# A change to a kernel

A Trainium2 kernel in Tile for eight cores. Each change is traced through the code before it is run; then its result is given, and at the end why.

## The inputs

From the reference program:

~~~python
kernel_name = 'mk_prb_d2_jaxref_r8_f4cc2d'
~~~

The reference program's inputs, by name, type and shape, before any split over the cores:

~~~text
L0_attn_hidden_states: bfloat16 [1, 1024, 512]
L0_attn_q_a_w: bfloat16 [512, 192]
L0_attn_q_a_norm_w: bfloat16 [192]
L0_attn_q_b_w: bfloat16 [192, 6144]
L0_attn_kv_a_w: bfloat16 [512, 128]
L0_attn_kv_a_norm_w: bfloat16 [64]
L0_attn_kv_b_w: bfloat16 [64, 8192]
L0_attn_o_w: bfloat16 [4096, 512]
L0_attn_idx_wq_w: bfloat16 [512, 2048]
L0_attn_idx_wk_w: bfloat16 [512, 128]
L0_attn_idx_weights_w: bfloat16 [512, 16]
L0_ffn_w1: bfloat16 [1376, 512]
L0_ffn_w3: bfloat16 [1376, 512]
L0_ffn_w2: bfloat16 [512, 1376]
L0_ffn_lora_A1: bfloat16 [16, 512]
L0_ffn_lora_B1: bfloat16 [1376, 16]
L0_ffn_lora_A3: bfloat16 [16, 512]
L0_ffn_lora_B3: bfloat16 [1376, 16]
L0_ffn_lora_A2: bfloat16 [16, 1376]
L0_ffn_lora_B2: bfloat16 [512, 16]
L1_attn_Wq: bfloat16 [512, 512]
L1_attn_Wkv: bfloat16 [512, 256]
L1_attn_Wo: bfloat16 [512, 512]
L1_attn_bo: bfloat16 [512]
L1_ffn_inter_w: bfloat16 [512, 2048]
L1_ffn_inter_b: bfloat16 [2048]
L1_ffn_output_w: bfloat16 [2048, 512]
L1_ffn_output_b: bfloat16 [512]
~~~

## The kernel

This version passes the check below.

~~~python
from statistics import NormalDist
import ml_dtypes
import numpy as np
import concourse.bass as bass
from concourse import mybir
BF = mybir.dt.bfloat16
F32 = mybir.dt.float32
H16 = mybir.dt.float16
A = mybir.AluOpType
AF = mybir.ActivationFunctionType
AX = mybir.AxisListType
ALL = ("core_a", "core_b", "hbm")
RG = [list(range(8))]
NI = 5
WIN = 20.0
Q0 = [0, 16, 32, 48, 64, 64, 96, 96]
CH = [(0,), (1,), (2,), (3,), (4, 5), (6, 7)]
def input_shard_spec():
    return {
        "L0_attn_q_b_w": (None, ALL),
        "L0_attn_kv_b_w": (None, ALL),
        "L0_attn_o_w": (ALL, None),
        "L0_ffn_w1": (ALL, None),
        "L0_ffn_w3": (ALL, None),
        "L0_ffn_w2": (ALL, None),
        "L0_ffn_lora_B1": (ALL, None),
        "L0_ffn_lora_B3": (ALL, None),
        "L0_ffn_lora_B2": (ALL, None),
    }
def _tables():
    p = np.arange(128)
    bft = np.zeros((8, 128, 1024 + 16 + 128), np.float32)
    f32t = np.zeros((8, 128, 160), np.float32)
    nd = NormalDist()
    inv = 1.0 / 10000.0 ** (np.arange(0, 64, 2, dtype=np.float32) / 64)
    for c in range(8):
        pos = 128 * (p // 16) + 16 * c + p % 16
        k = np.arange(1024)
        bft[c, :, 0:1024] = np.where(k[None, :] <= pos[:, None], 0.0, -1e30)
        bft[c, :, 1024:1040] = (p[:, None] <= 16 * c + np.arange(16)[None, :]).astype(np.float32)
        ang = pos[:, None].astype(np.float32) * inv[None, :].astype(np.float32)
        cs, sn = np.cos(ang), np.sin(ang)
        tab = np.concatenate([cs, cs, -sn, sn], 1)
        bft[c, :, 1040:1168] = tab
        f32t[c, :, 0:128] = tab
        for i in range(128):
            n = float(max(pos[i] + 1, 129))
            z = nd.inv_cdf(1.0 - min(127.5 / n, 0.97))
            f32t[c, i, 128] = 1.0 / (128.0 * (i // 16 + 1))
            f32t[c, i, 129] = z
            f32t[c, i, 130] = 1.0 / (n * nd.pdf(z))
        f32t[c, :, 131:131 + NI + 1] = WIN * 2.0 ** -np.arange(0, NI + 1)
        f32t[c, :, 140:148] = np.arange(8)
    n8 = np.arange(128)
    mg = np.zeros((128, 16, 32), np.float32)
    for g in range(16):
        for q in range(32):
            mg[:, g, q] = (q == 8 * (g % 4) + n8 % 8)
    cb = np.concatenate([np.eye(128, dtype=np.float32), mg.reshape(128, 512)], 1)
    b16 = ml_dtypes.bfloat16
    return bft.astype(b16), f32t, cb.astype(b16)
def kernel(tc, ins, outs):
    nc = tc.nc
    PE, V, S, G, SY = nc.tensor, nc.vector, nc.scalar, nc.gpsimd, nc.sync
    out = outs[0]
    bft_np, f32t_np, cb_np = _tables()
    d_bft = nc.inline_tensor(bft_np, name="tab_bf")
    d_f32 = nc.inline_tensor(f32t_np, name="tab_f32")
    d_cb = nc.inline_tensor(cb_np, name="tab_c")
    def I(n):
        return ins[n][tuple(slice(None) for _ in ins[n].shape)]
    with tc.sbuf_pool(name="sb", bufs=1) as sb, tc.psum_pool(name="pS", bufs=2) as pS, tc.psum_pool(name="pA", bufs=4) as pA, tc.manual_schedule():
        TAGS = {"wiq": "big", "evo": "big", "wf2": "big", "ew13": "big2", "wf1": "big2", "eq0": "e8a", "wo1": "e8a", "eq1": "e8b", "wqP": "e8b",
                "QT": "e8c", "eO": "e8c", "qpe": "f4a", "eB": "f4a", "q1": "f4b", "KV1": "f4b", "q2": "f4c", "V1": "f4c", "iqT": "P2", "hT": "wp",
                "w13": "f4e", "OT": "f4e", "mw13": "f3a", "gl": "f3a", "lA2": "f3b", "gT": "f3b", "jf": "f4g", "QT1": "f4g", "ixs": "f4h", "O1T": "f4h", "O1": "w2", "mB": "ikrow", "O0": "f4g",
                "sl1": "w2", "mw2": "kb", "bi": "wo0", "bo2": "kb", "wkv1": "lA", "bft": "f5", "wq1": "f5", "ixb": "f2a", "x1": "f2a", "jb": "f2b", "mask": "f2b",
                "xn": "f1a", "x2": "f1a", "mq0": "f1b", "xn1": "f1b", "mq1": "f1c", "x1T": "f1c"}
        def t(shape, dt, name, tag=None, bufs=None):
            kw = {}
            tag = tag or TAGS.get(name)
            if tag:
                kw["tag"] = tag
            if bufs:
                kw["bufs"] = bufs
            return sb.tile(shape, dt, name=name, **kw)
        def psA(name="psa"):
            return pA.tile([128, 512], F32, name=name, tag="a")
        def psS(name="pss"):
            return pS.tile([128, 2, 512], F32, name=name, tag="s")
        def cpy(e, o, i):
            if e is S:
                S.activation(o, i, AF.Copy)
            else:
                e.tensor_copy(o, i)
        pid = SY.partition_id()
        xo = t([128, 512], BF, "xo")
        xsrc = I("L0_attn_hidden_states")[0].rearrange("(m c t) d -> c m t d", m=8, c=8)
        SY.dma_start(out=xo[:], in_=xsrc[bass.ds(pid, 1)])
        cb = t([128, 640], BF, "cb")
        S.dma_start(out=cb[:], in_=d_cb[:, :])
        ident = cb[:, 0:128]
        wp = t([128, 4, 448], BF, "wp")
        wiw = t([128, 4, 16], BF, "wiw")
        eps = t([128, 1], F32, "eps")
        V.memset(eps[:], 1e-5)
        dum = t([128, 1], F32, "dum")
        S.activation(dum[:], eps[:], AF.Sqrt)
        S.dma_start(out=wp[:, :, 128:256], in_=I("L0_attn_idx_wk_w").rearrange("(k p) n -> p k n", p=128))
        SY.dma_start(out=wp[:, :, 0:128], in_=I("L0_attn_kv_a_w").rearrange("(k p) n -> p k n", p=128))
        S.dma_start(out=wiw[:], in_=I("L0_attn_idx_weights_w").rearrange("(k p) n -> p k n", p=128))
        SY.dma_start(out=wp[:, :, 256:448], in_=I("L0_attn_q_a_w").rearrange("(k p) n -> p k n", p=128))
        f32t = t([128, 160], F32, "f32t")
        SY.dma_start(out=f32t[:], in_=d_f32[:, :, :][bass.ds(pid, 1)])
        w13 = t([128, 2, 2, 512], BF, "w13")
        lA = t([16, 2, 512], BF, "lA")
        lB = t([128, 2, 2, 16], BF, "lB")
        for i, n in enumerate(["L0_ffn_w1", "L0_ffn_w3"]):
            SY.dma_start(out=w13[:, i, 0, :], in_=I(n)[0:128, :])
            SY.dma_start(out=w13[0:44, i, 1, :], in_=I(n)[128:172, :])
        for i in range(2):
            S.dma_start(out=lA[:, i, :], in_=I("L0_ffn_lora_A%d" % (1 + 2 * i)))
            S.dma_start(out=lB[:, i, 0, :], in_=I("L0_ffn_lora_B%d" % (1 + 2 * i))[0:128, :])
            S.dma_start(out=lB[0:44, i, 1, :], in_=I("L0_ffn_lora_B%d" % (1 + 2 * i))[128:172, :])
        lA2 = t([16, 1376], BF, "lA2")
        lB2 = t([64, 16], BF, "lB2")
        S.dma_start(out=lA2[:], in_=I("L0_ffn_lora_A2"))
        S.dma_start(out=lB2[:], in_=I("L0_ffn_lora_B2"))
        wiq = t([128, 4, 2048], BF, "wiq")
        wiqs = I("L0_attn_idx_wq_w").rearrange("(k p) n -> p k n", p=128)
        for b in range(4):
            SY.dma_start(out=wiq[:, :, 512 * b:512 * b + 512], in_=wiqs[:, :, 512 * b:512 * b + 512])
        qb0 = t([128, 768], BF, "qb0")
        qb1 = t([64, 768], BF, "qb1")
        kb = t([64, 1024], BF, "kb")
        nq0 = t([128, 1], BF, "nq0")
        nq1 = t([64, 1], BF, "nq1")
        nkv = t([64, 1], BF, "nkv")
        G.dma_start(out=qb0[:], in_=I("L0_attn_q_b_w")[0:128, :])
        G.dma_start(out=qb1[:], in_=I("L0_attn_q_b_w")[128:192, :])
        G.dma_start(out=kb[:], in_=I("L0_attn_kv_b_w"))
        G.dma_start(out=nq0[:], in_=I("L0_attn_q_a_norm_w")[0:128].unsqueeze(1))
        G.dma_start(out=nq1[:], in_=I("L0_attn_q_a_norm_w")[128:192].unsqueeze(1))
        G.dma_start(out=nkv[:], in_=I("L0_attn_kv_a_norm_w").unsqueeze(1))
        bft = t([128, 1168], BF, "bft")
        SY.dma_start(out=bft[:], in_=d_bft[:, :, :][bass.ds(pid, 1)])
        cbias = bft[:, 0:1024]
        wo0 = t([128, 4, 512], BF, "wo0")
        SY.dma_start(out=wo0[:], in_=I("L0_attn_o_w").rearrange("(h p) n -> p h n", p=128))
        w2 = t([64, 1376], BF, "w2")
        SY.dma_start(out=w2[:], in_=I("L0_ffn_w2"))
        ones = t([128, 128], BF, "ones")
        G.memset(ones[:], 1.0)
        cap = t([128, 1], F32, "cap")
        G.memset(cap[:], 3e38)
        G.memset(cap[0:16, :], -1e29)
        dmk = t([128, 32], BF, "dmk")
        G.memset(dmk[:, 0:16], 0.0)
        wie = t([128, 4, 16, 8], BF, "wie")
        G.tensor_copy(wie[:].rearrange("p k n e -> p (k n) e"), wiw[:].rearrange("p k n -> p (k n)").unsqueeze(2).broadcast_to([128, 64, 8]))
        G.tensor_scalar(kb[:], kb[:], nkv[:], None, A.mult)
        G.tensor_scalar(qb0[:], qb0[:], nq0[:], None, A.mult)
        G.tensor_scalar(qb1[:], qb1[:], nq1[:], None, A.mult)
        def allgather(dst, src, stream):
            with tc.collective(replica_groups=RG, shared_outs=[dst], sems=1, stream=stream) as cc:
                (rs,) = cc.sems
                inc = cc.remote_dma_broadcast_einops(dst, src, remote_sem=rs, repeat="R p f -> S p R f")
                cc.wait_inc(rs, inc, acquire=[dst])
        def ln_stats(x, tag):
            st = t([128, 6], F32, "st" + tag)
            mv = t([128, 2], F32, "mv" + tag)
            r = t([128, 2], F32, "r" + tag)
            V.bn_stats(st[:], x)
            V.bn_aggr(mv[:], st[:])
            S.activation(r[:, 0:1], mv[:, 1:2], AF.Sqrt, bias=eps[:])
            V.reciprocal(r[:, 1:2], r[:, 0:1])
            return mv[:, 0:1], r[:, 1:2]
        def rms(x, n, tag):
            j = t([128, n], BF, "rj" + tag)
            r = t([128, 3], F32, "rr" + tag)
            S.activation(j[:], x, AF.Square, accum_out=r[:, 0:1])
            S.activation(r[:, 1:2], r[:, 0:1], AF.Sqrt, scale=1.0 / n, bias=eps[:])
            V.reciprocal(r[:, 2:3], r[:, 1:2])
            return r[:, 2:3]
        def transpose4(src, dst, e=V):
            ps = psA()
            for k in range(4):
                PE.matmul(ps[:, 128 * k:128 * k + 128], lhsT=src[:, 128 * k:128 * k + 128], rhs=ident, start=True, stop=True)
            cpy(e, dst[:].rearrange("p k q -> p (k q)"), ps[:])
        warm = t([128, 512], BF, "warm", tag="f2b")
        V.memset(warm[:], 0.0)
        pw = psS()
        for i in range(21):
            PE.matmul(pw[:, 0, :], lhsT=warm[:, 0:128], rhs=warm[:], start=True, stop=True)
        mu, rstd = ln_stats(xo[:], "0")
        xf = t([128, 512], F32, "xf", tag="f4a")
        xn = t([128, 512], H16, "xn")
        xnl = t([128, 512], H16, "xnl", tag="f4b")
        V.tensor_scalar(xf[:], xo[:], mu, rstd, A.subtract, A.mult)
        S.activation(xn[:], xf[:], AF.Copy)
        V.tensor_tensor(xnl[:], xf[:], xn[:], A.subtract)
        xnT = t([128, 4, 128], H16, "xnT")
        xlT = t([128, 4, 128], H16, "xlT", tag="f4c")
        transpose4(xn, xnT, S)
        transpose4(xnl, xlT, V)
        pp = psA("pp")
        for k in range(4):
            PE.matmul(pp[:, 0:448], lhsT=xnT[:, k, :], rhs=wp[:, k, :], start=k == 0, stop=k == 3, skip_group_check=True)
        for k in range(4):
            PE.matmul(pp[:, 128:256], lhsT=xlT[:, k, :], rhs=wp[:, k, 128:256], start=False, stop=k == 3, skip_group_check=True)
        krow = t([128, 128], H16, "krow")
        ikrow = t([128, 2, 128], H16, "ikrow")
        kr = rms(pp[:, 0:64], 64, "k")
        V.tensor_copy(ikrow[:, 0], pp[:, 128:256])
        V.tensor_tensor(ikrow[:, 1], pp[:, 128:256], ikrow[:, 0], A.subtract)
        kview = pp[:, 64:128].rearrange("p (i two) -> p two i", two=2)
        C2 = f32t[:, 0:64].rearrange("p (two i) -> p two i", two=2)
        S2 = f32t[:, 64:128].rearrange("p (two i) -> p two i", two=2)
        kt = t([128, 2, 2, 32], F32, "kt")
        V.tensor_tensor(kt[:, 0], kview, C2, A.mult)
        V.tensor_tensor(kt[:, 1, 0], kview[:, 1], S2[:, 0], A.mult)
        V.tensor_tensor(kt[:, 1, 1], kview[:, 0], S2[:, 1], A.mult)
        V.tensor_tensor(krow[:, 64:128].rearrange("p (two i) -> p two i", two=2), kt[:, 0], kt[:, 1], A.add)
        V.tensor_scalar(krow[:, 0:64], pp[:, 0:64], kr, None, A.mult)
        qr_ = rms(pp[:, 256:448], 192, "q")
        qn = t([128, 192], H16, "qn")
        V.tensor_scalar(qn[:], pp[:, 256:448], qr_, None, A.mult)
        iqT = t([128, 2, 16, 16, 8], H16, "iqT")
        def iq_head(hq):
            ps = psA()
            for hh in range(4):
                h = 4 * hq + hh
                for k in range(4):
                    for i, xx in enumerate((xnT, xlT)):
                        PE.matmul(ps[:, 128 * hh:128 * hh + 128], lhsT=wiq[:, k, 128 * h:128 * h + 128], rhs=xx[:, k, :], start=k + i == 0, stop=k + i == 4)
            return ps
        def iq_evac(hq, ps):
            pv = ps[:].rearrange("p (h g e) -> p g h e", h=4, e=8)
            hs = slice(4 * hq, 4 * hq + 4)
            S.activation(iqT[:, 0, :, hs, :], pv, AF.Copy)
            V.tensor_tensor(iqT[:, 1, :, hs, :], pv, iqT[:, 0, :, hs, :], A.subtract)
        lBT = t([16, 2, 172], BF, "lBT")
        lB2T = t([16, 64], BF, "lB2T")
        ps = psA()
        for i in range(2):
            PE.matmul(ps[0:16, 172 * i:172 * i + 128], lhsT=lB[:, i, 0, :], rhs=ident, start=True, stop=True)
            PE.matmul(ps[0:16, 172 * i + 128:172 * i + 172], lhsT=lB[0:44, i, 1, :], rhs=ident[0:44, 0:44], start=True, stop=True)
        PE.matmul(ps[0:16, 344:408], lhsT=lB2[:], rhs=ident[0:64, 0:64], start=True, stop=True)
        S.activation(lBT[:].rearrange("p a b -> p (a b)"), ps[0:16, 0:344], AF.Copy, scale=2.0)
        S.activation(lB2T[:], ps[0:16, 344:408], AF.Copy, scale=2.0)
        mw13 = t([128, 2, 4, 172], H16, "mw13")
        for i in range(2):
            for kp in range(2):
                ps = psA()
                for kk in range(2):
                    k = 2 * kp + kk
                    o = 172 * kk
                    ks = slice(128 * k, 128 * k + 128)
                    PE.matmul(ps[:, o:o + 172], lhsT=lA[:, i, ks], rhs=lBT[:, i, :], start=True, stop=False, skip_group_check=True)
                    PE.matmul(ps[:, o:o + 128], lhsT=w13[:, i, 0, ks], rhs=ident, start=False, stop=True, skip_group_check=True)
                    PE.matmul(ps[:, o + 128:o + 172], lhsT=w13[0:44, i, 1, ks], rhs=ident[0:44, 0:44], start=False, stop=True, skip_group_check=True)
                cpy(V if kp else S, mw13[:, i, 2 * kp:2 * kp + 2, :].rearrange("p k o -> p (k o)"), ps[:, 0:344])
        ps = psA()
        PE.matmul(ps[:, 0:128], lhsT=krow[:], rhs=ident, start=True, stop=True)
        for i in range(2):
            PE.matmul(ps[:, 128 + 128 * i:256 + 128 * i], lhsT=ikrow[:, i], rhs=ident, start=True, stop=True)
        mA = t([128, 384], H16, "mA")
        V.tensor_copy(mA[:], ps[:, 0:384])
        eA = t([128, 8, 384], H16, "eA")
        allgather(eA[:], mA[:], "A")
        ew13 = t([128, 8, 2, 4, 172], H16, "ew13")
        allgather(ew13[:].rearrange("p r a b c -> p r (a b c)"), mw13[:].rearrange("p a b c -> p (a b c)"), "W13")
        p0 = iq_head(0)
        iq_evac(0, p0)
        ps = psA()
        PE.matmul(ps[:, 0:128], lhsT=qn[:, 0:128], rhs=ident, start=True, stop=True)
        PE.matmul(ps[0:64, 128:256], lhsT=qn[:, 128:192], rhs=ident, start=True, stop=True)
        qlT0 = t([128, 128], H16, "qlT0")
        qlT1 = t([64, 128], H16, "qlT1")
        S.activation(qlT0[:], ps[:, 0:128], AF.Copy)
        S.activation(qlT1[:], ps[0:64, 128:256], AF.Copy)
        p1 = iq_head(1)
        kbT = t([128, 4, 2, 64], BF, "kbT")
        ps = psA()
        for h in range(4):
            for v in range(2):
                PE.matmul(ps[:, (2 * h + v) * 64:(2 * h + v) * 64 + 64], lhsT=kb[:, h * 256 + v * 128:h * 256 + v * 128 + 128], rhs=ident[0:64, 0:64], start=True, stop=True)
        V.tensor_copy(kbT[:].rearrange("p a b c -> p (a b c)"), ps[:])
        iq_evac(1, p1)
        qbT = t([128, 4, 192], BF, "qbT")
        for hp in range(2):
            ps = psA()
            for hh in range(2):
                h = 2 * hp + hh
                PE.matmul(ps[:, hh * 192:hh * 192 + 128], lhsT=qb0[:, h * 192:h * 192 + 128], rhs=ident, start=True, stop=True)
                PE.matmul(ps[:, hh * 192 + 128:hh * 192 + 192], lhsT=qb1[:, h * 192:h * 192 + 128], rhs=ident[0:64, 0:64], start=True, stop=True)
            S.activation(qbT[:, 2 * hp:2 * hp + 2, :].rearrange("p a b -> p (a b)"), ps[:, 0:384], AF.Copy)
        p2 = iq_head(2)
        mq0 = t([128, 2, 256], H16, "mq0")
        mq1 = t([64, 2, 256], H16, "mq1")
        ps = psA()
        ps2 = psA()
        for h in range(4):
            PE.matmul(ps[:, 64 * h:64 * h + 64], lhsT=qbT[:, h, 0:128], rhs=kbT[:, h, 0, :], start=True, stop=True)
            PE.matmul(ps2[0:64, 64 * h:64 * h + 64], lhsT=qbT[:, h, 128:192], rhs=kbT[:, h, 0, :], start=True, stop=True)
        for src, dst in ((qb0, mq0), (qb1, mq1)):
            sv = src[:].rearrange("p (h c) -> p h c", h=4)[:, :, 128:192].rearrange("p h (i two) -> p h two i", two=2)
            dv = dst[:, 1, :].rearrange("p (h two i) -> p h two i", h=4, two=2)
            for tw in range(2):
                G.tensor_copy(dv[:, :, tw], sv[:, :, tw])
        iq_evac(2, p2)
        S.activation(mq0[:, 0, :], ps[:, 0:256], AF.Copy)
        V.tensor_copy(mq1[:, 0, :], ps2[0:64, 0:256])
        eq0 = t([128, 8, 2, 256], H16, "eq0")
        eq1 = t([64, 8, 2, 256], H16, "eq1")
        allgather(eq0[:].rearrange("p r a b -> p r (a b)"), mq0[:].rearrange("p a b -> p (a b)"), "Q0")
        allgather(eq1[:].rearrange("p r a b -> p r (a b)"), mq1[:].rearrange("p a b -> p (a b)"), "Q1")
        p3 = iq_head(3)
        G.tensor_copy(dmk[:, 16:32], bft[:, 1024:1040])
        iq_evac(3, p3)
        ps = psA()
        for k in range(4):
            for i, xx in enumerate((xnT, xlT)):
                PE.matmul(ps[:, 0:128], lhsT=wie[:, k].rearrange("p n e -> p (n e)"), rhs=xx[:, k, :], start=k + i == 0, stop=k + i == 4)
        Wg = t([128, 16, 32], F32, "Wg")
        V.tensor_tensor(
            Wg[:].rearrange("p (a b) c -> p a b c", a=4),
            ps[:, 0:128].rearrange("p (a c) -> p a c", a=4).unsqueeze(2).broadcast_to([128, 4, 4, 32]),
            cb[:, 128:640].rearrange("p (a b c) -> p a b c", a=4, b=4), A.mult)
        ikv = [eA[:, :, 128 + 128 * i:256 + 128 * i].rearrange("p r (j t) -> p j r t", t=16) for i in range(2)]
        ix = [psA("ix0"), psA("ix1")]
        zero = warm
        for b in range(2):
            PE.matmul(ix[b][:], lhsT=ident, rhs=zero[:], start=True, stop=False, skip_group_check=True)
        RB = [t([128, 4, 1024], F32, "RB%d" % i, tag="P%d" % i) for i in range(2)]
        slot = [0]
        def score(g, eng):
            m = g // 2
            n = 128 * (m + 1)
            ps = psS()
            lt = [iqT[:, i, g].rearrange("p h e -> p (h e)") for i in range(2)]
            for b in range(2):
                j0, j1 = 4 * b, min(4 * b + 4, m + 1)
                if j1 <= j0:
                    continue
                for i, (a_, b_) in enumerate(((0, 0), (0, 1), (1, 0))):
                    PE.matmul(ps[:, b, 0:(j1 - j0) * 128].rearrange("p (j r t) -> p j r t", r=8, t=16), lhsT=lt[a_], rhs=ikv[b_][:, j0:j1], start=i == 0, stop=i == 2)
            R = RB[(slot[0] // 4) % 2][:, slot[0] % 4, 0:n]
            slot[0] += 1
            pv = ps[:].rearrange("p a b -> p (a b)")[:, 0:n]
            if eng is S:
                S.activation(R, pv, AF.Relu)
            else:
                V.tensor_scalar(R, pv, 0.0, None, A.max)
            return R
        def wsum(batch):
            for b in range(2):
                for g, R in batch:
                    gb = g // 4
                    nn = min(512, 128 * (g // 2 + 1) - 512 * b)
                    if nn <= 0:
                        continue
                    PE.matmul(ix[b][32 * gb:32 * gb + 32, 0:nn], lhsT=Wg[:, g, :], rhs=R[:, 512 * b:512 * b + nn], start=False, stop=False, tile_position=(0, 32 * gb), skip_group_check=True)
        C2b = bft[:, 1040:1104]
        S2b = bft[:, 1104:1168]
        qpe = t([128, 32, 64], H16, "qpe")
        q1 = t([128, 32, 64], H16, "q1")
        q2 = t([128, 32, 64], H16, "q2")
        def qpe_mm():
            for c in range(4):
                ps = psA()
                o3 = ps[:].rearrange("p (r b) -> p r b", r=2)
                PE.matmul(o3, lhsT=qlT0[:], rhs=eq0[:, 2 * c:2 * c + 2, 1, :], start=True, stop=False)
                PE.matmul(o3, lhsT=qlT1[:], rhs=eq1[:, 2 * c:2 * c + 2, 1, :], start=False, stop=True)
                S.activation(qpe[:, 8 * c:8 * c + 8, :].rearrange("p h d -> p (h d)"), ps[:], AF.Copy)
        def rope():
            for c in range(2):
                hs = slice(16 * c, 16 * c + 16)
                V.tensor_tensor(q1[:, hs], qpe[:, hs], C2b.unsqueeze(1).broadcast_to([128, 16, 64]), A.mult)
                V.tensor_tensor(q2[:, hs, 0:32], qpe[:, hs, 32:64], S2b[:, 0:32].unsqueeze(1).broadcast_to([128, 16, 32]), A.mult)
                V.tensor_tensor(q2[:, hs, 32:64], qpe[:, hs, 0:32], S2b[:, 32:64].unsqueeze(1).broadcast_to([128, 16, 32]), A.mult)
                V.tensor_tensor(q1[:, hs], q1[:, hs], q2[:, hs], A.add)
        batches = [[15, 11, 7, 3], [14, 10, 6, 2], [13, 9, 5, 1], [12, 8, 4, 0]]
        prev = None
        for bi_, gs_ in enumerate(batches):
            cur = []
            for gi, g in enumerate(gs_):
                cur.append((g, score(g, (V, S, V, S)[gi] if bi_ % 2 else (S, V, S, V)[gi])))
                if gi == 1 and prev:
                    wsum(prev)
            prev = cur
            if bi_ == 1:
                qpe_mm()
            if bi_ == 2:
                rope()
        wsum(prev)
        x = t([128, 1024], F32, "ixs")
        xb = t([128, 1024], BF, "ixb")
        jb = t([128, 1024], BF, "jb")
        jf = t([128, 1024], F32, "jf")
        sm = t([128, 32], F32, "sm")
        for b in range(2):
            hb = slice(512 * b, 512 * b + 512)
            S.activation(jf[:, hb], ix[b][:], AF.Copy, accum_out=sm[:, b:b + 1])
            V.tensor_tensor(xb[:, hb], ix[b][:], cbias[:, hb], A.add)
        for b in range(2):
            hb = slice(512 * b, 512 * b + 512)
            S.activation(jf[:, hb], ix[b][:], AF.Square, accum_out=sm[:, 2 + b:3 + b])
            V.tensor_tensor(x[:, hb], ix[b][:], cbias[:, hb], A.add)
        def topk():
            V.tensor_tensor(sm[:, 4:6], sm[:, 0:4:2], sm[:, 1:4:2], A.add)
            V.tensor_scalar(sm[:, 4:6], sm[:, 4:6], f32t[:, 128:129], None, A.mult)
            V.scalar_tensor_tensor(sm[:, 6:7], sm[:, 4:5], sm[:, 4:5], sm[:, 5:6], A.mult, A.subtract)
            S.activation(sm[:, 7:8], sm[:, 6:7], AF.Sqrt, scale=-1.0, bias=eps[:])
            tt = t([128, 1], F32, "tt")
            V.scalar_tensor_tensor(tt[:], sm[:, 7:8], f32t[:, 129:130], sm[:, 4:5], A.mult, A.add)
            D = t([128, NI + 1], F32, "Dt")
            V.tensor_scalar(jb[:], xb[:], tt[:], 0.0, A.is_ge, A.add, accum_out=sm[:, 8:9])
            V.tensor_tensor(sm[:, 9:10], sm[:, 7:8], f32t[:, 130:131], A.mult)
            V.tensor_scalar(D[:], f32t[:, 131:131 + NI + 1], sm[:, 9:10], None, A.mult)
            V.tensor_scalar(sm[:, 8:9], sm[:, 8:9], -127.5, sm[:, 9:10], A.add, A.mult)
            V.tensor_tensor(tt[:], tt[:], sm[:, 8:9], A.add)
            for i in range(NI):
                V.tensor_scalar(jb[:], xb[:], tt[:], 0.0, A.is_ge, A.add, accum_out=sm[:, 5:6])
                V.tensor_scalar(sm[:, 6:7], sm[:, 5:6], 127.5, 0.5, A.is_ge, A.subtract)
                V.scalar_tensor_tensor(tt[:], D[:, i:i + 1], sm[:, 6:7], tt[:], A.mult, A.add)
            V.scalar_tensor_tensor(sm[:, 7:8], D[:, NI:NI + 1], 1.05, tt[:], A.mult, A.add)
            V.tensor_scalar(jb[:], xb[:], sm[:, 7:8], 0.0, A.is_ge, A.add, accum_out=sm[:, 8:9])
            V.scalar_tensor_tensor(jf[:], jb[:], -2e30, x[:], A.mult, A.add)
            V.max(sm[:, 16:24], jf[:])
            V.tensor_scalar(sm[:, 9:10], sm[:, 8:9], -1.0, 127.0, A.mult, A.add)
            V.scalar_tensor_tensor(sm[:, 24:32], f32t[:, 140:148], sm[:, 9:10], sm[:, 16:24], A.is_equal, A.mult, accum_out=sm[:, 10:11])
            V.tensor_scalar(sm[:, 11:12], sm[:, 10:11], cap[:], -1e29, A.min, A.max)
            mask = t([128, 1024], BF, "mask")
            V.tensor_scalar(mask[:], x[:], sm[:, 11:12], None, A.is_ge)
            return mask
        KT = t([128, 8, 128], H16, "KT")
        for j in range(8):
            G.tensor_copy(KT[:, j, :].rearrange("p (r t) -> p r t", t=16), eA[:, :, 16 * j:16 * j + 16])
        mask = topk()
        Vt = t([128, 8, 65], H16, "Vt")
        ps = psA()
        for j in range(8):
            PE.matmul(ps[:, 64 * j:64 * j + 64], lhsT=KT[0:64, j, :], rhs=ident[0:64, 0:64], start=True, stop=True)
        S.activation(Vt[:, :, 0:64], ps[:].rearrange("p (j c) -> p j c", j=8), AF.Copy)
        G.memset(Vt[:, :, 64:65], 1.0)
        PT3 = [t([128, 2, 8, 4, 128], BF, "PT%d" % i, tag="P%d" % i) for i in range(3)]
        for i in (2, 0, 1):
            for j in range(1, 8):
                G.memset(PT3[i][:, :, j, :, 0:16 * j], 0.0)
        PH = [PT3[2], PT3[0], PT3[1], PT3[2]]
        QT = t([128, 32, 128], H16, "QT")
        def qt(c):
            ps = psA()
            for hh in range(4):
                h = 4 * c + hh
                sl = slice(128 * hh, 128 * hh + 128)
                PE.matmul(ps[0:64, sl], lhsT=eq0[:, c, 0, 64 * hh:64 * hh + 64], rhs=qlT0[:], start=True, stop=False, skip_group_check=True)
                PE.matmul(ps[0:64, sl], lhsT=eq1[:, c, 0, 64 * hh:64 * hh + 64], rhs=qlT1[:], start=False, stop=True, skip_group_check=True)
                PE.matmul(ps[64:128, sl], lhsT=q1[:, h, :], rhs=ident, start=True, stop=True, skip_group_check=True)
            S.activation(QT[:, 4 * c:4 * c + 4, :].rearrange("p h q -> p (h q)"), ps[:], AF.Copy)
        def spack(ps, js):
            if len(js) == 1:
                w = 128 - Q0[js[0]]
                return [[ps[:, u, 0:4 * w].rearrange("p (h q) -> p h q", h=4) for u in range(2)]]
            w = 128 - Q0[js[0]]
            return [[ps[:, u, 4 * ji * w:4 * (ji + 1) * w].rearrange("p (h q) -> p h q", h=4) for u in range(2)] for ji in range(2)]
        def expall(P, ci, ps, scale):
            js = CH[ci]
            w = 128 - Q0[js[0]]
            if len(js) == 1:
                S.activation(P[:, :, js[0], :, Q0[js[0]]:128], ps[:, :, 0:4 * w].rearrange("p u (h q) -> p u h q", h=4), AF.Exp, scale=scale)
            else:
                S.activation(P[:, :, js[0]:js[0] + 2, :, Q0[js[0]]:128].rearrange("p u j h q -> p u (j h) q"),
                             ps[:, :, 0:8 * w].rearrange("p u (x q) -> p u x q", q=w), AF.Exp, scale=scale)
        def s0(hg, ci):
            ps = psS()
            pk = spack(ps, CH[ci])
            for ji, j in enumerate(CH[ci]):
                for u in range(2):
                    h0 = 8 * hg + 4 * u
                    PE.matmul(pk[ji][u], lhsT=KT[:, j, :], rhs=QT[:, h0:h0 + 4, Q0[j]:128], start=True, stop=True)
            expall(PH[hg], ci, ps, 192.0 ** -0.5)
        gl = t([128, 1376], H16, "gl")
        sl1 = t([128, 2, 344], F32, "sl1", tag="w2")
        def ffn0(c):
            p1 = psA("p1")
            p3 = psA("p3")
            for i, p_ in enumerate((p1, p3)):
                for k in range(4):
                    PE.matmul(p_[:, 0:344].rearrange("p (r o) -> p r o", r=2), lhsT=xnT[:, k, :], rhs=ew13[:, 2 * c:2 * c + 2, i, k, :], start=k == 0, stop=k == 3)
            cs = slice(344 * c, 344 * c + 344)
            S.activation(sl1[:, c % 2], p1[:, 0:344], AF.Silu)
            V.tensor_tensor(gl[:, cs], p3[:, 0:344], sl1[:, c % 2], A.mult)
        gT = t([128, 11, 128], H16, "gT")
        def gtr(c):
            a0, a1 = ((0, 4), (4, 8), (8, 11))[c]
            ps = psA()
            for a in range(a0, a1):
                n = min(128, 1376 - 128 * a)
                PE.matmul(ps[0:n, 128 * (a - a0):128 * (a - a0) + 128], lhsT=gl[:, 128 * a:128 * a + n], rhs=ident, start=True, stop=True)
            if c < 2:
                S.activation(gT[:, a0:a1, :].rearrange("p a b -> p (a b)"), ps[:], AF.Copy)
            else:
                S.activation(gT[:, 8:10, :].rearrange("p a b -> p (a b)"), ps[:, 0:256], AF.Copy)
                S.activation(gT[0:96, 10, :], ps[0:96, 256:384], AF.Copy)
        mvo = t([128, 2, 512], H16, "mvo")
        for pr in range(2):
            ps = psA()
            for hh in range(2):
                PE.matmul(ps[64 * hh:64 * hh + 64, :], lhsT=kbT[:, 2 * pr + hh, 1, :], rhs=wo0[:, 2 * pr + hh, :], start=True, stop=True, tile_position=(0, 64 * hh))
            S.activation(mvo[:, pr, :], ps[:], AF.Copy)
        mw2 = t([128, 11, 64], H16, "mw2")
        S.activation(mw2[:, 10, :], ident[:, 0:64], AF.Copy, scale=0.0)
        for c, (a0, a1) in enumerate(((0, 8), (8, 11))):
            ps = psA()
            for a in range(a0, a1):
                n = min(128, 1376 - 128 * a)
                o = ps[0:n, 64 * (a - a0):64 * (a - a0) + 64]
                PE.matmul(o, lhsT=lA2[:, 128 * a:128 * a + n], rhs=lB2T[:], start=True, stop=False, skip_group_check=True)
                PE.matmul(o, lhsT=w2[:, 128 * a:128 * a + n], rhs=ident[0:64, 0:64], start=False, stop=True, skip_group_check=True)
            if c == 0:
                S.activation(mw2[:, 0:8, :].rearrange("p a b -> p (a b)"), ps[:], AF.Copy)
            else:
                S.activation(mw2[:, 8:10, :].rearrange("p a b -> p (a b)"), ps[:, 0:128], AF.Copy)
                S.activation(mw2[0:96, 10, :], ps[0:96, 128:192], AF.Copy)
        evo = t([128, 8, 2, 512], H16, "evo")
        allgather(evo[:].rearrange("p r a b -> p r (a b)"), mvo[:].rearrange("p a b -> p (a b)"), "VO")
        ew2 = t([128, 8, 11, 64], H16, "ew2")
        allgather(ew2[:].rearrange("p r a b -> p r (a b)"), mw2[:].rearrange("p a b -> p (a b)"), "W2")
        for hg in range(3):
            qt(2 * hg)
            qt(2 * hg + 1)
            for ci in range(6):
                s0(hg, ci)
        qt(6)
        qt(7)
        for c in range(4):
            ffn0(c)
        for c in range(3):
            gtr(c)
        maskT = t([128, 8, 128], BF, "maskT")
        for b in range(2):
            ps = psA()
            for jj in range(4):
                j = 4 * b + jj
                PE.matmul(ps[:, 128 * jj:128 * jj + 128], lhsT=mask[:, 128 * j:128 * j + 128], rhs=ident, start=True, stop=True)
            cpy(V, maskT[:, 4 * b:4 * b + 4, :].rearrange("p j q -> p (j q)"), ps[:])
        def maskmul(hg):
            for j in range(8):
                e = G if j in (3, 6, 7) else V
                pv = PH[hg][:, :, j, :, Q0[j]:128]
                q_ = Q0[j]
                mv_ = maskT[:, j, q_:128].unsqueeze(1).unsqueeze(1).broadcast_to([128, 2, 4, 128 - q_])
                e.tensor_tensor(pv, pv, mv_, A.mult)
        O0 = t([128, 32, 64], H16, "O0")
        OT = t([128, 16, 128], H16, "OT")
        den = t([128, 2, 64], F32, "den")
        def pv0(hu):
            hg, u = hu // 2, hu % 2
            po = psA("po")
            for hh in range(4):
                for j in range(8):
                    PE.matmul(po[:, 65 * hh:65 * hh + 65], lhsT=PH[hg][:, u, j, hh], rhs=Vt[:, j, :], start=j == 0, stop=j == 7, skip_group_check=True)
            return po
        def norm0(hu, po):
            po3 = po[:, 0:260].rearrange("p (h c) -> p h c", h=4)
            h4 = slice(4 * hu, 4 * hu + 4)
            V.reciprocal(den[:, 0, h4], po3[:, :, 64])
            V.tensor_tensor(O0[:, h4, :], po3[:, :, 0:64], den[:, 0, h4].unsqueeze(2).broadcast_to([128, 4, 64]), A.mult)
        def ot0(hg):
            ps = psA()
            for a in range(4):
                PE.matmul(ps[:, 128 * a:128 * a + 128], lhsT=O0[:, 8 * hg + 2 * a:8 * hg + 2 * a + 2, :].rearrange("p h c -> p (h c)"), rhs=ident, start=True, stop=True)
            S.activation(OT[:, 4 * hg:4 * hg + 4, :].rearrange("p a q -> p (a q)"), ps[:], AF.Copy)
        maskmul(0)
        for hg in range(4):
            pa = pv0(2 * hg)
            if hg < 2:
                maskmul(hg + 1)
            norm0(2 * hg, pa)
            pb = pv0(2 * hg + 1)
            norm0(2 * hg + 1, pb)
            if hg == 0:
                for ci in range(6):
                    s0(3, ci)
            if hg == 1:
                maskmul(3)
            ot0(hg)
        y0 = psA("y0")
        for a in range(11):
            n = min(128, 1376 - 128 * a)
            PE.matmul(y0[:].rearrange("p (r o) -> p r o", r=8), lhsT=gT[0:n, a, :], rhs=ew2[0:n, :, a, :], start=a == 0, stop=False)
        for a in range(16):
            PE.matmul(y0[:], lhsT=OT[:, a, :], rhs=evo[:, a // 2, a % 2, :], start=False, stop=a == 15)
        S.activation(dum[:], eps[:], AF.Sqrt)
        x1 = t([128, 512], F32, "x1")
        V.tensor_tensor(x1[:], y0[:], xo[:], A.add)
        wkv1 = t([128, 4, 256], BF, "wkv1")
        SY.dma_start(out=wkv1[:], in_=I("L1_attn_Wkv").rearrange("(k p) n -> p k n", p=128))
        wq1 = t([128, 4, 512], BF, "wq1")
        SY.dma_start(out=wq1[:], in_=I("L1_attn_Wq").rearrange("(k p) n -> p k n", p=128))
        bi = t([1, 2048], BF, "bi")
        SY.dma_start(out=bi[:], in_=I("L1_ffn_inter_b").unsqueeze(0))
        bo2 = t([1, 2, 512], BF, "bo2")
        SY.dma_start(out=bo2[:, 0, :], in_=I("L1_attn_bo").unsqueeze(0))
        SY.dma_start(out=bo2[:, 1, :], in_=I("L1_ffn_output_b").unsqueeze(0))
        wo1 = t([128, 4, 512], BF, "wo1")
        SY.dma_start(out=wo1[:], in_=I("L1_attn_Wo").rearrange("(k p) n -> p k n", p=128))
        wf1 = t([128, 4, 2048], BF, "wf1")
        SY.dma_start(out=wf1[:], in_=I("L1_ffn_inter_w").rearrange("(k p) n -> p k n", p=128))
        wf2 = t([128, 16, 512], BF, "wf2")
        SY.dma_start(out=wf2[:], in_=I("L1_ffn_output_w").rearrange("(k p) n -> p k n", p=128))
        wqP = t([128, 4, 8, 4, 32], BF, "wqP")
        G.memset(wqP[:].rearrange("p a b c d -> p (a b c d)"), 0.0)
        for k in range(4):
            for a in range(2):
                G.tensor_copy(wqP[:, k, 4 * a:4 * a + 4, :, 0:16],
                              wq1[:, k, 256 * a:256 * a + 256].rearrange("p (g r d) -> p r g d", g=4, r=4))
        mu1, rstd1 = ln_stats(x1[:], "1")
        xn1 = t([128, 512], H16, "xn1")
        V.tensor_scalar(xn1[:], x1[:], mu1, rstd1, A.subtract, A.mult)
        x1T = t([128, 4, 128], H16, "x1T")
        transpose4(xn1, x1T, V)
        ps = psA()
        for a in range(2):
            for k in range(4):
                PE.matmul(ps[:, 128 * a:128 * a + 128], lhsT=wkv1[:, k, 128 * a:128 * a + 128], rhs=x1T[:, k, :], start=k == 0, stop=k == 3)
        mB = t([128, 256], H16, "mB")
        V.tensor_copy(mB[:], ps[:, 0:256])
        eB = t([128, 8, 256], H16, "eB")
        allgather(eB[:], mB[:], "B")
        QT1 = t([128, 8, 128], H16, "QT1")
        for a in range(2):
            ps = psA()
            for r in range(4):
                for k in range(4):
                    PE.matmul(ps[:, 128 * r:128 * r + 128], lhsT=wqP[:, k, 4 * a + r].rearrange("p g d -> p (g d)"), rhs=x1T[:, k, :], start=k == 0, stop=k == 3)
            V.tensor_copy(QT1[:, 4 * a:4 * a + 4, :].rearrange("p a b -> p (a b)"), ps[:])
        V1 = t([128, 8, 8, 17], H16, "V1")
        G.memset(V1[:, :, :, 16:17], 1.0)
        hT = t([128, 16, 128], H16, "hT")
        for c in range(4):
            ps = psA()
            for f in range(4):
                F = 4 * c + f
                sl = slice(128 * f, 128 * f + 128)
                PE.matmul(ps[:, sl], lhsT=bi[:, 128 * F:128 * F + 128], rhs=ones[0:1, :], start=True, stop=False)
                for k in range(4):
                    PE.matmul(ps[:, sl], lhsT=wf1[:, k, 128 * F:128 * F + 128], rhs=x1T[:, k, :], start=False, stop=k == 3)
            S.activation(hT[:, 4 * c:4 * c + 4, :].rearrange("p a b -> p (a b)"), ps[:], AF.Gelu_apprx_tanh)
        KV1 = t([128, 2, 8, 128], H16, "KV1")
        for a in range(2):
            V.tensor_copy(KV1[:, a].rearrange("p j (r t) -> p j r t", t=16), eB[:, :, 128 * a:128 * a + 128].rearrange("p r (j t) -> p j r t", t=16))
        U = [PT3[0], PT3[1], PT3[2], PT3[0]]
        def s1(i, ci):
            a, pr = i // 2, i % 2
            ps = psS()
            pk = spack(ps, CH[ci])
            for ji, j in enumerate(CH[ci]):
                for u in range(2):
                    g = 2 * pr + u
                    gs = slice(32 * g, 32 * g + 16)
                    PE.matmul(pk[ji][u], lhsT=KV1[gs, a, j, :], rhs=QT1[gs, 4 * a:4 * a + 4, Q0[j]:128], start=True, stop=True, tile_position=(32 * g, 0))
            expall(U[i], ci, ps, 0.25)
            for j in CH[ci]:
                pv = U[i][:, :, j, :, Q0[j]:16 * j + 16]
                w = 16 * j + 16 - Q0[j]
                V.tensor_tensor(pv, pv, dmk[:, 32 - w:32].unsqueeze(1).unsqueeze(1).broadcast_to([128, 2, 4, w]), A.mult)
        def v1(a):
            for b in range(2):
                ps = psA()
                for jj in range(4):
                    PE.matmul(ps[:, 128 * jj:128 * jj + 128], lhsT=KV1[:, a, 4 * b + jj, :], rhs=ident, start=True, stop=True)
                V.tensor_copy(V1[:, 4 * b:4 * b + 4, 4 * a:4 * a + 4, 0:16], ps[:].rearrange("p (j g d) -> p j g d", j=4, g=4)[:, :, :, 16:32])
        O1 = t([128, 512], H16, "O1")
        O1T = t([128, 4, 128], H16, "O1T")
        def pv1(i, h8s):
            a, pr = i // 2, i % 2
            for h8 in h8s:
                hh = 8 * pr + h8
                for j in range(8):
                    PE.matmul(pos[a][:, 17 * hh:17 * hh + 17], lhsT=U[i][:, h8 // 4, j, h8 % 4], rhs=V1[:, j, 4 * a + hh // 4, :], start=j == 0, stop=j == 7, skip_group_check=True)
        def norm1(a, po):
            po3 = po[:, 0:272].rearrange("p (h c) -> p h c", h=16)
            h16 = slice(16 * a, 16 * a + 16)
            V.reciprocal(den[:, 1, h16], po3[:, :, 16])
            V.tensor_tensor(O1[:, 256 * a:256 * a + 256].rearrange("p (h c) -> p h c", h=16), po3[:, :, 0:16], den[:, 1, h16].unsqueeze(2).broadcast_to([128, 16, 16]), A.mult)
        for ci in range(6):
            s1(0, ci)
        v1(0)
        y1 = psA("y1")
        for i in range(2):
            PE.matmul(y1[:], lhsT=ones[0:1, :], rhs=bo2[:, i, :], start=i == 0, stop=False)
        for ci in range(6):
            s1(1, ci)
            for f in range(16 * ci // 6, 16 * (ci + 1) // 6):
                PE.matmul(y1[:], lhsT=hT[:, f, :], rhs=wf2[:, f, :], start=False, stop=False)
        v1(1)
        pos = [psA("poa"), psA("pob")]
        for ci in range(6):
            s1(2, ci)
            pv1(0, range(8 * ci // 6, 8 * (ci + 1) // 6))
        for ci in range(6):
            s1(3, ci)
            pv1(1, range(8 * ci // 6, 8 * (ci + 1) // 6))
        norm1(0, pos[0])
        pv1(2, range(8))
        pv1(3, range(8))
        norm1(1, pos[1])
        transpose4(O1, O1T)
        for r in range(4):
            PE.matmul(y1[:], lhsT=O1T[:, r, :], rhs=wo1[:, r, :], start=False, stop=r == 3)
        x2 = t([128, 512], BF, "x2")
        V.tensor_tensor(x2[:], y1[:], x1[:], A.add)
        eO = t([128, 8, 512], BF, "eO")
        allgather(eO[:], x2[:], "O")
        osrc = out[0].rearrange("(m c t) d -> c m t d", m=8, c=8)
        for c in range(8):
            (SY if c % 2 else S).dma_start(out=osrc[c], in_=eO[:, c, :])
~~~

## The check

Each version is built for the chip and then run in the instruction-level simulator with its race detector on. The run must end, and the outputs must be finite and agree with the reference within bounds. A version can fail by a data race, a semaphore race, a deadlock, NaN or inf, wrong values, a read of memory that it has not written, or a refusal by the build. The simulator fills memory that was never written with NaN and refuses most reads of bytes that still belong to an earlier tile. Tile gives a tile its slot at its first write; tiles of one tag take their slots in the order in which the code first writes them, while other ready work may be reordered; a deadlock over slots is found when the kernel is built.

## Change 1, to the kernel above

~~~diff
--- before.py
+++ after.py
@@ -153,6 +153,8 @@
         cap = t([128, 1], F32, "cap")
         G.memset(cap[:], 3e38)
         G.memset(cap[0:16, :], -1e29)
+        zero16 = t([128, 136], BF, "zero16")
+        G.memset(zero16[:], 0.0)
         dmk = t([128, 32], BF, "dmk")
         G.memset(dmk[:, 0:16], 0.0)
         wie = t([128, 4, 16, 8], BF, "wie")
@@ -326,6 +328,9 @@
             Wg[:].rearrange("p (a b) c -> p a b c", a=4),
             ps[:, 0:128].rearrange("p (a c) -> p a c", a=4).unsqueeze(2).broadcast_to([128, 4, 4, 32]),
             cb[:, 128:640].rearrange("p (a b c) -> p a b c", a=4, b=4), A.mult)
+        KT = t([128, 8, 128], H16, "KT")
+        for j in range(8):
+            G.tensor_copy(KT[:, j, :].rearrange("p (r t) -> p r t", t=16), eA[:, :, 16 * j:16 * j + 16])
         ikv = [eA[:, :, 128 + 128 * i:256 + 128 * i].rearrange("p r (j t) -> p j r t", t=16) for i in range(2)]
         ix = [psA("ix0"), psA("ix1")]
         zero = warm
@@ -379,6 +384,17 @@
                 V.tensor_tensor(q2[:, hs, 0:32], qpe[:, hs, 32:64], S2b[:, 0:32].unsqueeze(1).broadcast_to([128, 16, 32]), A.mult)
                 V.tensor_tensor(q2[:, hs, 32:64], qpe[:, hs, 0:32], S2b[:, 32:64].unsqueeze(1).broadcast_to([128, 16, 32]), A.mult)
                 V.tensor_tensor(q1[:, hs], q1[:, hs], q2[:, hs], A.add)
+        QT = t([128, 32, 128], H16, "QT")
+        def qt(c):
+            ps = psA()
+            for hh in range(4):
+                h = 4 * c + hh
+                sl = slice(128 * hh, 128 * hh + 128)
+                PE.matmul(ps[0:64, sl], lhsT=eq0[:, c, 0, 64 * hh:64 * hh + 64], rhs=qlT0[:], start=True, stop=False, skip_group_check=True)
+                PE.matmul(ps[0:64, sl], lhsT=eq1[:, c, 0, 64 * hh:64 * hh + 64], rhs=qlT1[:], start=False, stop=True, skip_group_check=True)
+                PE.matmul(ps[64:128, sl], lhsT=q1[:, h, :], rhs=ident, start=True, stop=True, skip_group_check=True)
+            S.activation(QT[:, 4 * c:4 * c + 4, :].rearrange("p h q -> p (h q)"), ps[:], AF.Copy)
+        Vt = t([128, 8, 65], H16, "Vt")
         batches = [[15, 11, 7, 3], [14, 10, 6, 2], [13, 9, 5, 1], [12, 8, 4, 0]]
         prev = None
         for bi_, gs_ in enumerate(batches):
@@ -392,7 +408,14 @@
                 qpe_mm()
             if bi_ == 2:
                 rope()
+        ps = psA()
+        for j in range(8):
+            PE.matmul(ps[:, 64 * j:64 * j + 64], lhsT=KT[0:64, j, :], rhs=ident[0:64, 0:64], start=True, stop=True)
+        S.activation(Vt[:, :, 0:64], ps[:].rearrange("p (j c) -> p j c", j=8), AF.Copy)
+        G.memset(Vt[:, :, 64:65], 1.0)
         wsum(prev)
+        qt(0)
+        qt(1)
         x = t([128, 1024], F32, "ixs")
         xb = t([128, 1024], BF, "ixb")
         jb = t([128, 1024], BF, "jb")
@@ -433,31 +456,12 @@
             mask = t([128, 1024], BF, "mask")
             V.tensor_scalar(mask[:], x[:], sm[:, 11:12], None, A.is_ge)
             return mask
-        KT = t([128, 8, 128], H16, "KT")
-        for j in range(8):
-            G.tensor_copy(KT[:, j, :].rearrange("p (r t) -> p r t", t=16), eA[:, :, 16 * j:16 * j + 16])
-        mask = topk()
-        Vt = t([128, 8, 65], H16, "Vt")
-        ps = psA()
-        for j in range(8):
-            PE.matmul(ps[:, 64 * j:64 * j + 64], lhsT=KT[0:64, j, :], rhs=ident[0:64, 0:64], start=True, stop=True)
-        S.activation(Vt[:, :, 0:64], ps[:].rearrange("p (j c) -> p j c", j=8), AF.Copy)
-        G.memset(Vt[:, :, 64:65], 1.0)
         PT3 = [t([128, 2, 8, 4, 128], BF, "PT%d" % i, tag="P%d" % i) for i in range(3)]
         for i in (2, 0, 1):
             for j in range(1, 8):
                 G.memset(PT3[i][:, :, j, :, 0:16 * j], 0.0)
         PH = [PT3[2], PT3[0], PT3[1], PT3[2]]
-        QT = t([128, 32, 128], H16, "QT")
-        def qt(c):
-            ps = psA()
-            for hh in range(4):
-                h = 4 * c + hh
-                sl = slice(128 * hh, 128 * hh + 128)
-                PE.matmul(ps[0:64, sl], lhsT=eq0[:, c, 0, 64 * hh:64 * hh + 64], rhs=qlT0[:], start=True, stop=False, skip_group_check=True)
-                PE.matmul(ps[0:64, sl], lhsT=eq1[:, c, 0, 64 * hh:64 * hh + 64], rhs=qlT1[:], start=False, stop=True, skip_group_check=True)
-                PE.matmul(ps[64:128, sl], lhsT=q1[:, h, :], rhs=ident, start=True, stop=True, skip_group_check=True)
-            S.activation(QT[:, 4 * c:4 * c + 4, :].rearrange("p h q -> p (h q)"), ps[:], AF.Copy)
+        mask = topk()
         def spack(ps, js):
             if len(js) == 1:
                 w = 128 - Q0[js[0]]
@@ -527,17 +531,15 @@
         allgather(evo[:].rearrange("p r a b -> p r (a b)"), mvo[:].rearrange("p a b -> p (a b)"), "VO")
         ew2 = t([128, 8, 11, 64], H16, "ew2")
         allgather(ew2[:].rearrange("p r a b -> p r (a b)"), mw2[:].rearrange("p a b -> p (a b)"), "W2")
-        for hg in range(3):
-            qt(2 * hg)
-            qt(2 * hg + 1)
+        for hg in range(2):
+            qt(2 * hg + 2)
+            qt(2 * hg + 3)
             for ci in range(6):
                 s0(hg, ci)
         qt(6)
         qt(7)
-        for c in range(4):
-            ffn0(c)
-        for c in range(3):
-            gtr(c)
+        s0(2, 0)
+        s0(2, 1)
         maskT = t([128, 8, 128], BF, "maskT")
         for b in range(2):
             ps = psA()
@@ -573,25 +575,48 @@
                 PE.matmul(ps[:, 128 * a:128 * a + 128], lhsT=O0[:, 8 * hg + 2 * a:8 * hg + 2 * a + 2, :].rearrange("p h c -> p (h c)"), rhs=ident, start=True, stop=True)
             S.activation(OT[:, 4 * hg:4 * hg + 4, :].rearrange("p a q -> p (a q)"), ps[:], AF.Copy)
         maskmul(0)
-        for hg in range(4):
-            pa = pv0(2 * hg)
-            if hg < 2:
-                maskmul(hg + 1)
-            norm0(2 * hg, pa)
-            pb = pv0(2 * hg + 1)
-            norm0(2 * hg + 1, pb)
-            if hg == 0:
-                for ci in range(6):
-                    s0(3, ci)
-            if hg == 1:
-                maskmul(3)
-            ot0(hg)
+        for ci in range(2, 6):
+            s0(2, ci)
+        pa = pv0(0)
+        pb = pv0(1)
+        maskmul(1)
+        norm0(0, pa)
+        norm0(1, pb)
+        for ci in range(6):
+            s0(3, ci)
+        ot0(0)
+        pa = pv0(2)
+        pb = pv0(3)
+        maskmul(2)
+        norm0(2, pa)
+        norm0(3, pb)
+        ffn0(0)
+        ffn0(1)
+        ot0(1)
+        pa = pv0(4)
+        pb = pv0(5)
+        maskmul(3)
+        norm0(4, pa)
+        norm0(5, pb)
+        ffn0(2)
+        ffn0(3)
+        ot0(2)
+        for c in range(3):
+            gtr(c)
         y0 = psA("y0")
+        def evo_mm(a0, a1, first, last):
+            for a in range(a0, a1):
+                PE.matmul(y0[:], lhsT=OT[:, a, :], rhs=evo[:, a // 2, a % 2, :], start=first and a == a0, stop=last and a == a1 - 1)
+        evo_mm(0, 12, True, False)
+        pa = pv0(6)
+        pb = pv0(7)
+        norm0(6, pa)
+        norm0(7, pb)
         for a in range(11):
             n = min(128, 1376 - 128 * a)
-            PE.matmul(y0[:].rearrange("p (r o) -> p r o", r=8), lhsT=gT[0:n, a, :], rhs=ew2[0:n, :, a, :], start=a == 0, stop=False)
-        for a in range(16):
-            PE.matmul(y0[:], lhsT=OT[:, a, :], rhs=evo[:, a // 2, a % 2, :], start=False, stop=a == 15)
+            PE.matmul(y0[:].rearrange("p (r o) -> p r o", r=8), lhsT=gT[0:n, a, :], rhs=ew2[0:n, :, a, :], start=False, stop=False)
+        ot0(3)
+        evo_mm(12, 16, False, True)
         S.activation(dum[:], eps[:], AF.Sqrt)
         x1 = t([128, 512], F32, "x1")
         V.tensor_tensor(x1[:], y0[:], xo[:], A.add)
@@ -685,30 +710,53 @@
             h16 = slice(16 * a, 16 * a + 16)
             V.reciprocal(den[:, 1, h16], po3[:, :, 16])
             V.tensor_tensor(O1[:, 256 * a:256 * a + 256].rearrange("p (h c) -> p h c", h=16), po3[:, :, 0:16], den[:, 1, h16].unsqueeze(2).broadcast_to([128, 16, 16]), A.mult)
+        y1 = psA("y1")
+        pos = [psA("poa"), psA("pob")]
+        def ffn2(ci):
+            if ci == 0:
+                for i in range(2):
+                    PE.matmul(y1[:], lhsT=ones[0:1, :], rhs=bo2[:, i, :], start=i == 0, stop=False)
+            for f in range(16 * ci // 6, 16 * (ci + 1) // 6):
+                PE.matmul(y1[:], lhsT=hT[:, f, :], rhs=wf2[:, f, :], start=False, stop=False)
         for ci in range(6):
             s1(0, ci)
-        v1(0)
-        y1 = psA("y1")
-        for i in range(2):
-            PE.matmul(y1[:], lhsT=ones[0:1, :], rhs=bo2[:, i, :], start=i == 0, stop=False)
-        for ci in range(6):
-            s1(1, ci)
-            for f in range(16 * ci // 6, 16 * (ci + 1) // 6):
-                PE.matmul(y1[:], lhsT=hT[:, f, :], rhs=wf2[:, f, :], start=False, stop=False)
-        v1(1)
-        pos = [psA("poa"), psA("pob")]
-        for ci in range(6):
-            s1(2, ci)
-            pv1(0, range(8 * ci // 6, 8 * (ci + 1) // 6))
+            if ci == 2:
+                v1(0)
+            if ci == 3:
+                v1(1)
+        for i in range(1, 3):
+            for ci in range(6):
+                s1(i, ci)
+                if i == 1:
+                    ffn2(ci)
+                pv1(i - 1, range(8 * ci // 6, 8 * (ci + 1) // 6))
+        norm1(0, pos[0])
+        PE.matmul(pos[1][:, 136:272], lhsT=ident, rhs=zero16[:, 0:136], start=True, stop=False, skip_group_check=True)
+        def pvj(ci):
+            for j in CH[ci]:
+                for h8 in range(8):
+                    hh = 8 + h8
+                    PE.matmul(pos[1][:, 17 * hh:17 * hh + 17], lhsT=U[3][:, h8 // 4, j, h8 % 4], rhs=V1[:, j, 4 + hh // 4, :], start=False, stop=j == 7, skip_group_check=True)
+        ps = None
         for ci in range(6):
             s1(3, ci)
-            pv1(1, range(8 * ci // 6, 8 * (ci + 1) // 6))
-        norm1(0, pos[0])
-        pv1(2, range(8))
-        pv1(3, range(8))
+            pv1(2, range(8 * ci // 6, 8 * (ci + 1) // 6))
+            if ci == 2:
+                ps = psA()
+                for k in range(2):
+                    PE.matmul(ps[:, 128 * k:128 * k + 128], lhsT=O1[:, 128 * k:128 * k + 128], rhs=ident, start=True, stop=True)
+                V.tensor_copy(O1T[:, 0:2].rearrange("p k q -> p (k q)"), ps[:, 0:256])
+                for r in range(2):
+                    PE.matmul(y1[:], lhsT=O1T[:, r, :], rhs=wo1[:, r, :], start=False, stop=False)
+            if ci > 0:
+                pvj(ci - 1)
+        pvj(5)
         norm1(1, pos[1])
-        transpose4(O1, O1T)
-        for r in range(4):
+        ps = psA()
+        for k in range(2, 4):
+            PE.matmul(ps[:, 128 * k:128 * k + 128], lhsT=O1[:, 128 * k:128 * k + 128], rhs=ident, start=True, stop=True)
+        V.tensor_copy(O1T[:, 2:4].rearrange("p k q -> p (k q)"), ps[:, 256:512])
+        for r in range(2, 4):
             PE.matmul(y1[:], lhsT=O1T[:, r, :], rhs=wo1[:, r, :], start=False, stop=r == 3)
         x2 = t([128, 512], BF, "x2")
         V.tensor_tensor(x2[:], y1[:], x1[:], A.add)
~~~

### Trace

1. Hunks in order.
- `zero16` [128,136] BF, 272 bytes per partition, memset by G.
- `KT` and its G copies move ahead of the scores.
- `QT`/`qt` (tag e8c) and `Vt` move up. The V transposes now sit before the last `wsum`, and `qt(0)`, `qt(1)` after it.
- The `PT3` memsets (tags P0, P1, P2) come before `topk()`.
- The layer-0 attention loop is re-ordered, with `ffn0`/`gtr` between heads. `y0` starts with `evo_mm(0, 12, ...)`.
- The layer-1 tail is re-ordered: `y1`, `poa`, `pob`, `v1`, `pv1`, a zero matmul into `pos[1][:, 136:272]`, and the new `pvj`. The output transposes are split in halves.

2. `zero16`: is it written before use? `G.memset(zero16[:], 0.0)` covers all 136 columns. As rhs with `lhsT=ident`, both BF and [128, ...], it gives 128x136 fp32 in one bank, which is legal. The growth is small and the total cannot be formed from a short sum.

3. `KT` early: it reads `eA`, and the `allgather` of `eA` with `acquire=[dst]` stands earlier. The tile has its own tag. The `Vt` transposes read `KT[0:64, j]` after that write. Tile adds the waits between G and PE.

4. pA slots around the scores: `ix0` and `ix1` hold two of four. The `Vt` `ps`, and one `ps` each for `qt(0)` and `qt(1)`, rotate through the other two. Each is freed by an S copy that needs nothing from `ix`. `qt(0)` reads `q1`, which `rope()` at `bi_ == 2` has finished. No cycle.

5. `PT3` memsets before `topk`: the P0 and P1 tags belonged to `RB`, last read by `wsum(prev)`. P2 belonged to `iqT`, last read by the last `score`. All those readers are earlier in the code and `topk` uses none of these tags, so the memsets can proceed.

6. Layer-0 order. `PH` is PT2, PT0, PT1, PT2. `s0(3, ci)` overwrites PT2 after `pv0(0)` and `pv0(1)`, the last readers of hg 0. `maskmul(1)` follows all `s0(1)`, `maskmul(2)` follows `s0(2, 0..5)`, and `maskmul(3)` follows `s0(3)`. Each stands before its own `pv0`: `maskmul(3)` precedes `pv0(6)`. `qt(2)`..`qt(5)` run in the hg loop and 6, 7 after it, so with 0 and 1 all eight exist; `s0(2)` needs heads 16-23 from `qt(4)`, `qt(5)`.

7. pA slots in that part: `pa`, `pb` are both released by `norm0` before `ffn0` takes `p1`, `p3`. Later `y0`, `pa`, `pb` hold three and `ot0(3)` takes one. `y0` starts with `start=first and a == a0`, true only at a=0. `evo_mm(0,12)` needs OT 0..11 from `ot0(0..2)`, all earlier. The gT terms use `start=False` and the last evo matmul ends the group. Nothing else writes that bank, so the sum is complete.

8. Reused tags: `gl` (f3a) follows `mw13`, `gT` (f3b) follows `lA2`, `sl1` (w2) follows `w2`. The readers of the earlier tiles stand in the gather and `mw2` code, ahead of the new `ffn0` places. `O1` (w2) comes after `sl1`. These close.

9. Layer-1 slots: `y1` is first written by `ffn2(0)` at i=1, after both `v1`. `poa` is first written by `pv1(0, ...)` and `pob` by the zero matmul. That leaves at least one slot for the `ps` at `ci == 2`, whose matmuls need only `O1` columns 0-255 from `norm1(0, pos[0])`. `pv1(0)` and `pv1(1)` both target a=0 and are done before that norm. `U[3]` is PT3[0], last read by `pv1(0)` before `s1(3, ci)`. No cycle or early overwrite.

10. Bank of `pos[1]`. Question: do the two accumulations in it disturb each other? `pv1(2, ...)` has a=1, pr=0, and writes columns 0:136 with `start=j == 0`. `pvj` writes columns 136:272 with `start=False` throughout, one j at a time for all eight heads. The PSUM page of the Trainium skill states that a `first_mm` matmul clears the written bits, not the data, over the whole 2 KiB bank on the quadrants it writes, whichever bytes it covers. Both outputs span 128 partitions, hence all four quadrants. PE matmuls run in program order.

11. The trips by hand, `pv1` ranges `8*ci//6` to `8*(ci+1)//6`:
- Before the loop: the zero matmul sets the bits of 136:272.
- ci=0: `pv1(2)` h8=0, start at j=0 clears the bank's bits. No `pvj`.
- ci=1: h8=1 clears again; `pvj(0)`, j=0, finds bits clear, overwrites zeros, and sets them. Harmless so far.
- ci=2: h8=2,3 clear twice; `pvj(1)`, j=1, finds bits clear and overwrites the j=0 sum.
- ci=3: h8=4; `pvj(2)` overwrites with j=2.
- ci=4: h8=5; `pvj(3)` overwrites with j=3.
- ci=5: h8=6,7 clear; `pvj(4)`: j=4 overwrites, j=5 adds.
- After: `pvj(5)`: j=6, 7 add.
Columns 136:272 thus hold only j=4..7. The zero seed does not help, since the bits it set are cleared at ci=0 and the loss is by overwriting.

12. What does `norm1(1, pos[1])` read? The denominator is column 16 of each head, a sum of U over j=4..7 against V1's ones. The `PT3` memset put zeros in `[..., j, :, 0:16*j]`, and `expall` writes only from `Q0[j]`, which is 64, 64, 96, 96 for j=4..7. For q below 64 all four blocks are exactly zero. So for query partitions 0-63 and hh 8..15 the denominator and numerators are 0. `V.reciprocal` of 0 gives inf, and `po3[:, :, 0:16]` times it is 0*inf, NaN. Partitions 64-127 get finite but wrong ratios.

13. Spread: `O1[:, 256:512]` goes through the second-half transposes, where a matmul with `ident` spreads NaN across columns, then into `y1`, `x2` and the output.

14. Weighing: the clear at ci=2..5 is certain on any schedule that keeps PE program order. No earlier step leaves a race, a stuck slot or an unwritten read. The wrong partial sums show first as inf in `den` and NaN in `O1`, ahead of any comparison of values. The remaining doubt is whether the simulator clears bits over the whole bank; if it cleared only the written columns, the sum would come out right. Forecast: NaN or inf.

Verdict before the run: it produces NaN or inf (chance of passing: 14 in 100).

### Result

The version produced NaN or inf.

~~~text
concourse.bass_interp.WorkerFailure: Worker process crashed during simulation: 1 (exit code 1), 2 (exit code 1), 3 (exit code 1), 4 (exit code 1), 5 (exit code 1), 6 (exit code 1), 7 (exit code 1), 8 (exit code 1)
Worker 1 raised bass_rust.NonfiniteError: den_1034 has 8192 nonfinite elements, 25%
(The other workers' errors are in this exception's `raised`, and on stderr.)
~~~

## Trying a fix

Steps 10 to 12 found it. den_1034 is `den`; 25% fits step 12's 64 partitions times 8 heads, 512 of the 2048 values `norm1(1, pos[1])` writes. The printed 8192 likely counts their bytes. The repair must keep `pv1(2)` from clearing the bank between `pvj` calls.

~~~diff
--- before.py
+++ after.py
@@ -705,5 +705,5 @@
                 hh = 8 * pr + h8
                 for j in range(8):
-                    PE.matmul(pos[a][:, 17 * hh:17 * hh + 17], lhsT=U[i][:, h8 // 4, j, h8 % 4], rhs=V1[:, j, 4 * a + hh // 4, :], start=j == 0, stop=j == 7, skip_group_check=True)
+                    PE.matmul(pos[a][:, 17 * hh:17 * hh + 17], lhsT=U[i][:, h8 // 4, j, h8 % 4], rhs=V1[:, j, 4 * a + hh // 4, :], start=j == 0 and i != 2, stop=j == 7, skip_group_check=True)
         def norm1(a, po):
             po3 = po[:, 0:272].rearrange("p (h c) -> p h c", h=16)
@@ -732,4 +732,5 @@
                 pv1(i - 1, range(8 * ci // 6, 8 * (ci + 1) // 6))
         norm1(0, pos[0])
+        PE.matmul(pos[1][:, 0:136], lhsT=ident, rhs=zero16[:, 0:136], start=True, stop=False, skip_group_check=True)
         PE.matmul(pos[1][:, 136:272], lhsT=ident, rhs=zero16[:, 0:136], start=True, stop=False, skip_group_check=True)
         def pvj(ci):
~~~

All 272 columns now hold zeros before either half accumulates, and no later matmul into `pos[1]` clears bits. Whether a first term meets a set or a clear bit, it lands on zero or overwrites; the next seven add. The patch needs no new tile or slot. `pv1(0)` and `pv1(1)` keep their starts, each head finishing before the next. The remaining risk is a later fault in the reordered tail or a value error that the inf hid. Chance of passing: 88 in 100.

The patched version passed the check.

The pass confirms that the patch cures the fault, though not on a chip, where it was not run. The interleaving stays and nothing is given up. No run tested the added zero matmul over `0:136` alone. "The printed 8192 likely counts their bytes" is false: `V.tensor_tensor` in `norm1` reads the 512 bad values broadcast over 16 columns, 8192 of 32768 elements, which is 25%.

## Why change 1 failed

The PSUM page of the Trainium skill gives the deciding rule: a `first_mm` matmul clears written bits over the whole bank on its quadrants, and a later one without it overwrites where the bit is clear. Before change 1 each head finished its eight j before the next start, and finished data stays. On a chip the harm is real, not run here: the page reports this clearing measured on trn2, with wrong numbers and no error.

The trace in hindsight. Steps 10 to 12 decide the case and hold; the ranges recount as h8 = 0; 1; 2,3; 4; 5; 6,7. The failing result settles step 14's doubt whether the simulator clears the whole bank, and the patched version's pass agrees. The failing run stopped at `den`, so step 13's spread of NaN to the output was not run.

To carry over. When a change interleaves two accumulation groups in one PSUM bank and quadrant, list every matmul with `start` true between the first and last partial sum of the other group. Disjoint columns and a zero seed do not protect it from a later start.
